# A change to a kernel

A Trainium2 kernel in raw Bass. Each change is traced through the code before it is run; then its result is given, and at the end why.

## The inputs

The reference program's inputs, by name, type and shape:

~~~text
x: float32 [32, 128, 128]
ctx_1024: float32 [32, 128, 128]
mask_Bx1xSxS2_ff0: float32 [32, 1, 128, 128]
mask_Bx1xSxS2_ik1: int32 [32, 1, 128, 128]
L0_xattn_wo_w: float32 [128, 128]
L0_xattn_wo_b: float32 [128]
L0_ffn_Wr: float32 [128, 8]
L0_ffn_br: float32 [8]
L0_ffn_W1: float32 [8, 128, 512]
L0_ffn_b1: float32 [8, 512]
L0_ffn_W2: float32 [8, 512, 128]
L0_ffn_b2: float32 [8, 128]
L1_xattn_wq: float32 [128, 128]
L1_xattn_wk: float32 [128, 128]
L1_xattn_wv: float32 [128, 128]
L1_xattn_wo: float32 [128, 128]
L1_xattn_bq: float32 [128]
L1_xattn_bk: float32 [128]
L1_xattn_bv: float32 [128]
L1_xattn_bo: float32 [128]
L1_ffn_clip_x: float32 [1]
L1_ffn_clip_down: float32 [1]
L1_ffn_w_gate: float32 [352, 128]
L1_ffn_w_up: float32 [352, 128]
L1_ffn_w_down: float32 [128, 352]
L2_xattn_Wq: float32 [128, 128]
L2_xattn_bq: float32 [128]
L2_xattn_Wk: float32 [128, 128]
L2_xattn_bk: float32 [128]
L2_xattn_Wv: float32 [128, 128]
L2_xattn_bv: float32 [128]
L2_xattn_Wo: float32 [128, 128]
L2_xattn_bo: float32 [128]
L2_ffn_slot_init: float32 [64, 128]
L2_ffn_slot_scale: float32 [64, 1]
L2_ffn_w1: float32 [64, 256]
L2_ffn_b1: float32 [64]
L2_ffn_w2: float32 [64, 64]
L2_ffn_b2: float32 [64]
L2_ffn_gru_wih: float32 [384, 128]
L2_ffn_gru_whh: float32 [384, 128]
L2_ffn_gru_bih: float32 [384]
L2_ffn_gru_bhh: float32 [384]
L2_ffn_wv: float32 [128, 128]
L2_ffn_bv: float32 [128]
L2_ffn_wo: float32 [128, 128]
L2_ffn_bo: float32 [128]
L2_ffn_tau: float32 [1]
L3_xattn_Wq: float32 [128, 1024]
L3_xattn_Wkv: float32 [128, 2048]
L3_xattn_Wout: float32 [1024, 128]
L3_xattn_bout: float32 [128]
L3_ffn_sw1: float32 [128, 256]
L3_ffn_sw2: float32 [128, 256]
L3_ffn_sw3: float32 [256, 128]
L3_ffn_ew1: float32 [8, 128, 256]
L3_ffn_ew2: float32 [8, 128, 256]
L3_ffn_ew3: float32 [8, 256, 128]
L3_ffn_rw: float32 [128, 8]
L3_ffn_rb: float32 [8]
~~~

## The kernel

This version passes the check below. Parts that the changes do not touch are left out, as marked.

~~~python
from contextlib import ExitStack
import concourse.bass as bass
import numpy as np
from concourse import mybir
F32 = mybir.dt.float32
BF16 = mybir.dt.bfloat16
F16 = mybir.dt.float16
I32 = mybir.dt.int32
ALU = mybir.AluOpType
ACT = mybir.ActivationFunctionType
AX = mybir.AxisListType.X
RMAX = bass.bass_isa.ReduceOp.max
P = 128
B, S, D = 32, 128, 128
G = 4
NG = B // G
T = G * S
H = 16
DH = D // H
DH3 = 64
IC3 = H * DH3 // P
BLK = 8
NU = G * H // BLK
# ... lines 24 to 29 left out
NC1 = len(CH1)
SLOTS, TOPS, HR = 64, 8, 64
EPS = 1e-5
MAGIC = 1.5 * 2.0 ** 23
QMAX = 127.0
NEG = -1.0e30
W_COLS = [("ident", 128), ("wo0", 128), ("wr0", E0), ("b2_0", 128),
# ... lines 37 to 41 left out
R_COLS = [("br0", E0), ("wo_b0", D), ("bv1", D), ("bo1", D), ("bv2", D), ("bo2", D), ("b2s", SLOTS),
          ("bih", 3 * D), ("bhh", 3 * D), ("bvs", D), ("bos", D), ("bout3", D), ("rb3", E3),
          ("clip_x", 1), ("clip_down", 1), ("tau", 1)]
def places(cols):
    at, out = 0, {}
    for name, n in cols:
        out[name] = (at, n)
        at += n
    return out, at
W_AT, W_N = places(W_COLS)
R_AT, R_N = places(R_COLS)
NT = 2 * T // P + E0 - 1
NQ = (NT + 3) // 4
PB = 2 * G
NP = NG // 2
NT0 = 2 * PB * S // P + E0 - 1
NQ0 = (NT0 + 3) // 4
NWS = 4
WT0 = 2 * HID0 + C0
TURN = NWS * WT0
TURN_BACK = TURN + NT0 * D
BACK = TURN_BACK + 12 * D
CONST = BACK + 2 * G * D
RANK_CONST = P + 24 + 8
GATE_T = CONST + RANK_CONST
INDEX = GATE_T + T
# ... lines 68 to 70 left out
SHARED = 4 * IC3 * D
# ... lines 72 to 77 left out
def build(nc, x_d, ctx_d, ctxT_d, mask0_d, mask1_d, w_d, r_d, rank_d, we0_d, we3_d, big3_d, wg_d, wu_d, wd_d, out_d):
    with ExitStack() as stack:
        def sb(name, shape, dt=F32):
            return stack.enter_context(nc.sbuf_tensor(name, shape, dt))
        def sem(name):
            return stack.enter_context(nc.semaphore(name))
# ... lines 84 to 96 left out
        half = sb("half", [P, G])
# ... lines 98 to 139 left out
        ps = stack.enter_context(nc.psum_tensor("ps", [P, 8, 512], F32))
        def W(name, p=P):
            a, n = W_AT[name]
            return w[0:p, a:a + n]
        def R(name):
            a, n = R_AT[name]
            return rows[:, a:a + n]
        def row_bcast(name, n):
            return R(name).unsqueeze(1).to_broadcast([P, n, R_AT[name][1]])
        def tiles(k, n=D):
            return ps[:, k, 0:G * n].rearrange("p (b n) -> p b n", b=G)
        ident = W("ident")
# ... lines 152 to 159 left out
        xs_d = [nc.dram_tensor(f"sorted_in_{g}", (NT0 * P, D), F32).ap() for g in range(NP)]
        ys_d = [nc.dram_tensor(f"sorted_out_{g}", (NT0 * P, D), F32).ap() for g in range(NP)]
        class Sorting:
            def __init__(self, const, index, batches, tiles):
                self.batches, self.tiles = batches, tiles
                self.fillable = batches * S // P
                self.tri = big[:, const:const + P]
                self.iota = big[0:1, const + P:const + P + tiles]
                self.fills = big[:, const + P + 24:const + P + 24 + self.fillable]
                self.idx = big[:, index:index + 2 * batches].bitcast(I32)
                self.gab = big[:, index + 2 * batches:index + 4 * batches]
                self.tile_e = big[0:1, index + 4 * batches:index + 4 * batches + tiles].bitcast(I32)
# ... lines 172 to 179 left out
        h_d = [nc.dram_tensor(f"hidden_{g}", (P, NC1, T), F32).ap() for g in range(NG)]
# ... lines 181 to 195 left out
        def isem(name):
            s = sem(name)
            counted.append(s)
            return s
# ... lines 200 to 239 left out
        def attention_sems(n, names):
            return {name: isem(f"{name}_{n}") for name in names}
# ... lines 242 to 256 left out
        def linker(v, semaphore):
            count = [0]
            def link(m):
                count[0] += 1
                m.then_inc(semaphore, 1)
                v.wait_ge(semaphore, count[0])
            return link
        def layernorm_stats_dve(v, f, n, x_number):
            if x_number:
                v.wait_ge(f.x_ready, x_number)
            for b in range(G):
                m = v.bn_stats(f.st[:, b, :], f.x[:, b, :])
            m.then_inc(f.ln_stats, 1)
            v.wait_ge(f.ln_stats, n)
            for b in range(G):
                m = v.bn_aggr(f.mv[:, b, :], f.st[:, b, :])
            m.then_inc(f.ln_mean, 1)
            v.wait_ge(f.ln_mean, n)
            v.tensor_scalar(f.ve[:, :], f.mv[:, :, 1], EPS, None, ALU.add).then_inc(f.ln_var, 1)
        def layernorm_pool(g, f, n):
            g.wait_ge(f.ln_var, n)
            g.tensor_tensor(f.rs[:, :], f.ve[:, :], half[:, :], ALU.pow).then_inc(f.ln_rstd, 1)
        def layernorm_apply_dve(v, f, n):
            v.wait_ge(f.ln_rstd, n)
            for b in range(G):
                m = v.tensor_scalar(f.y[:, b, :], f.x[:, b, :], f.mv[:, b, 0:1], f.rs[:, b:b + 1], ALU.subtract,
                                    ALU.mult)
            m.then_inc(f.y_ready, 1)
        def router_pe(pe, wr, bank, rows_T):
            for b in range(G):
                m = pe.matmul(ps[:, bank, b * E0:(b + 1) * E0], rows_T[:, b * S:(b + 1) * S], wr, start=True, stop=True)
            m.then_inc(moe["logits"], 1)
        def router_dve(v, link, bias, sel, bank=7, n=1):
# ... lines 290 to 307 left out
        def router_gates_dve(v, link, sel, gate, n=1):
            v.wait_ge(moe["gate_exp"], n)
            link(v.tensor_tensor(gate, gate, sel, ALU.mult))
            link(v.tensor_reduce(gs[:, G:2 * G], gate, AX, ALU.add))
            link(v.reciprocal(gs[:, 2 * G:3 * G], gs[:, G:2 * G]))
            v.tensor_tensor(gate, gate, gs[:, 2 * G:3 * G].unsqueeze(2).to_broadcast([P, G, E0]),
                            ALU.mult).then_inc(moe["gates"], 1)
            v.wait_ge(moe["gates"], n)
        def router_act(a, gate, n=1):
            a.wait_ge(moe["shifted"], n)
            a.activation(gate, lg[:, :, :], ACT.Exp).then_inc(moe["gate_exp"], 1)
        def sorted_order(tiles):
            order = []
            for t in range(tiles + 2):
                if t < tiles and t % 4 == 0:
                    order.insert(max(0, len(order) - 2), ("turn", t // 4))
                if t < tiles:
                    order.append(("hidden", t))
                if t >= 2:
                    order.append(("output", t - 2))
                    if (t - 2) % 4 == 3 or t - 2 == tiles - 1:
                        order.append(("back", (t - 2) // 4))
            return order
        def quad(q, tiles=NT):
            return 4 * q, min(4 * q + 4, tiles)
        def rank_pe(pe, sort, picked, bank, n_sel):
            n = sort.batches
            pe.wait_ge(moe["sel"], n_sel)
            pe.matmul(ps[:, bank, 0:(n + 1) * E0], sort.tri, picked.rearrange("p b e -> p (b e)"), start=True, stop=False)
            for b in range(n):
                m = pe.matmul(ps[:, bank, (b + 1) * E0:(n + 1) * E0].rearrange("p (b e) -> p b e", e=E0), ones[:, :],
                              picked[:, b:b + 1, :].to_broadcast([P, n - b, E0]), start=False, stop=(b == n - 1))
            m.then_inc(moe["rank"], 1)
# ... lines 341 to 379 left out
        with nc.Block() as block:
# ... lines 381 to 395 left out
            def _(g):
                g.memset(ones[:, :], 1.0)
                g.memset(half[:, :], -0.5)
                g.memset(hmax[:, :], 0.0)
                g.memset(va[:, :, :, :], 0.0).then_inc(setup_g, 1)
                g.wait_ge(setup_g, 1)
                g.memset(h_all[:, 13:15, :].rearrange("p a t -> p (a t)")[:, 0:G * H * (DH + 1)]
                         .rearrange("p (n d) -> p n d", d=DH + 1)[:, :, DH:DH + 1], 1.0)
                g.memset(va[:, :, :, DH:DH + 1], 1.0).then_inc(setup_g, 1)
            @block.vector
            def _(v):
# ... lines 407 to 411 left out
                v.wait_ge(small_loaded, 16 * n_small)
                v.tensor_copy(identb[:, :], ident).then_inc(w_rounded, 1)
                for t in range(7):
                    m, n = (P, FF1) if t == 6 else (CH1[t % 3][1], D)
# ... lines 416 to 430 left out
                    else:
                        for c, (at, mc) in enumerate(CH1):
                            v.tensor_copy(wdq[0:mc, c, :], pw[0:mc, c * P:(c + 1) * P])
                v.tensor_scalar(hT[:, 7, 0:P], ident, sc[:, 0:1], None, ALU.mult).then_inc(diag_ready, 1)
                v.wait_ge(scales_psum, 1)
                v.tensor_copy(dscB[:, :], ps[:, 7, 0:P])
# ... lines 437 to 473 left out
            def _(a):
                a.wait_ge(small_loaded, 16 * n_small)
                a.activation(sc[:, 6:7], R("clip_x"), ACT.Sigmoid)
                a.activation(sc[:, 7:8], R("clip_down"), ACT.Sigmoid)
        first, last = counted[0].num, counted[-1].num
        assert [s.num for s in counted] == list(range(first, last + 1))
        def next_iteration():
            nc.gpsimd.dma_reset(range(moe["scattered"].num, moe["gathered"].num + 1))
            nc.gpsimd.sem_clear(range(first, last + 1))
            nc.all_engine_barrier()
        def mask0_add(v, out, scores, mask):
            return v.tensor_tensor(out, scores, mask.unsqueeze(1).to_broadcast([P, BLK, S]), ALU.add)
        def mask1_clip(v, out, scores, mask):
            return v.scalar_tensor_tensor(out, scores, -100.0, mask.unsqueeze(1).to_broadcast([P, BLK, S]),
                                          ALU.max, ALU.min)
        ORDER = [(layer, g) for layer in range(2) for g in range(NG)]
        NST = len(ORDER)
        NUN = NST * NU
        TILES_AT = [34 + 17 * p for p in range(NP)]
        TILES_LEN = 17
        TILE_PLACES = (0, 1, 2, 2)
        def stream(j):
            return ORDER[j] if 0 <= j < NST else (None, None)
# ... lines 497 to 508 left out
        def tiles_at(place, n):
            return [tile_table[(place, n, i)] for i in range(len(TILE_PLACES)) if (place, n, i) in tile_table]
# ... lines 511 to 538 left out
        def x_group(g):
            return x_all[:, bass.ds(g * G, G), :]
        front.y, late.y, last_ln.y = front_y, y, y
        with nc.Block() as block:
# ... lines 543 to 562 left out
                def load_weights(k):
                    g, t = divmod(k, NT0)
                    if t == 0 or k < NWS:
                        sp.wait_ge(moe["tiles"], g + 1)
                    if k >= NWS:
                        sp.wait_ge(moe["expert"], k - NWS + 1)
                    e = sp.value_load(sort0[g].tile_e[:, t:t + 1], min_val=0, max_val=E0 - 1)
                    sp.dma_start(ws0[:, k % NWS, :], we0_d[bass.ds(e, 1), :, :].rearrange("e p n -> p (e n)"))\
                        .then_inc(weights_loaded[k % NWS], 16)
                def load_sorted(g):
                    sp.wait_ge(moe["scattered"], 16 * 2 * PB * (g + 1))
                    if g:
                        sp.wait_ge(moe["xT_psum"], NQ0 * g)
                    sp.dma_start(xs0[:, :, :], xs_d[g].rearrange("(t p) d -> p t d", p=P))\
                        .then_inc(moe["sorted_loaded"], 16)
# ... lines 578 to 602 left out
            def _(pe):
                aux_read = []
                def aux(reader):
                    if aux_read:
                        pe.wait_ge(*aux_read[-1])
                    aux_read.append(reader)
                def turn_y(f, n, reader):
                    pe.wait_ge(f.y_ready, n)
                    aux(reader)
                    for b in range(G):
                        m = pe.transpose(ps[:, 6, b * P:(b + 1) * P], f.y[:, b, :], ident)
                    m.then_inc(f.yT_psum, 1)
# ... lines 615 to 639 left out
                def work(place, n):
# ... lines 641 to 686 left out
                    if layer == 0 and here == (0, 4):
                        pe.wait_ge(moe["gates"], g + 1)
                        aux((moe["gateT"], g + 1))
                        for b in range(G):
                            m = pe.transpose(ps[0:E0, 6, b * S:(b + 1) * S], gates0[g % 2][:, b, :], ident)
                        m.then_inc(moe["gateT_psum"], 1)
                    layer, g = stream(j - 3)
# ... lines 694 to 713 left out
                for n in range(NUN + 2 * NU):
# ... lines 715 to 734 left out
                    if 0 <= n - 1 < NUN:
                        p = n - 1
                        for k in range(BLK):
# ... lines 738 to 741 left out
                            m = pe.transpose(ps[:, 2 + k // 4, (k % 4) * S:(k % 4 + 1) * S],
                                             pb[:, p % 2, k * S:(k + 1) * S], ident)
                            if k % 4 == 3:
                                m.then_inc(s["transposed"], 1)
# ... lines 746 to 763 left out
                    if 0 <= n - 3 < NUN:
                        pe.wait_ge(s["o_read"], n - 2)
                        for i in range(2):
                            m = pe.transpose(ps[:, 4, (2 + i) * P:(3 + i) * P], ou[:, i * S:(i + 1) * S], ident)
                        m.then_inc(s["o_turned"], 1)
                    work(2, n)
# ... lines 770 to 858 left out
                def pow_(f, n):
                    layernorm_pool(g_, f, n)
                def values(j, g):
                    g_.wait_ge(loaded[j % 2], loaded_by[j])
                    if j >= 2:
                        g_.wait_ge(s["pv"], NU * (j - 1))
                    g_.tensor_copy(vas[j % 2][:, :, :, 0:DH].rearrange("p b h d -> p (b h) d"),
                                   ctx[:, :, :].rearrange("p b (h d) -> p (b h) d", h=H)).then_inc(v_pool, 1)
# ... lines 867 to 907 left out
            def _(v):
                link = linker(v, router_steps)
                def stats(f, g, n):
                    f.x = x_group(g)
                    layernorm_stats_dve(v, f, n, 0)
                def apply(f, g, n):
                    f.x = x_group(g)
                    layernorm_apply_dve(v, f, n)
                def queries(j, there, heads_mask):
                    v.wait_ge(*there)
                    if j >= 2:
                        v.wait_ge(s["scores"], NU * (j - 1))
                    for i in range(4):
                        m = v.tensor_scalar(qms[j % 2][:, i, :], qT[:, :], heads_mask[:, i:i + 1], None, ALU.mult)
                    m.then_inc(s["q_ready"], 1)
                def tile(g, kind, t):
                    k = NT0 * g + t
                    if kind == "hidden" and k % 2:
                        v.wait_ge(moe["hid_psum"], k + 1)
                        if k >= 4:
                            v.wait_ge(moe["expert"], k - 3)
                        for c in range(C0):
                            m = v.tensor_scalar(hT[:, k % 4, c * P:(c + 1) * P], ps[:, 5, c * P:(c + 1) * P],
                                                b1_0[:, k % NWS, c:c + 1], 0.0, ALU.add, ALU.max)
                        m.then_inc(moe["hid_dve"], 1)
# ... lines 933 to 947 left out
                def work(place, n):
# ... lines 949 to 1003 left out
                    if layer == 1 and here == (3, 1):
                        v.wait_ge(last_ln.y_ready, g + 1)
                        y3 = y[:, :, :].rearrange("p b d -> p (b d)")
                        v.tensor_copy(h_all[:, g * NC1, :], y3)
                        v.tensor_reduce(ymax[:, g:g + 1], y3, AX, ALU.max, apply_absolute_value=True)
                    layer, g = stream(j - 2)
# ... lines 1010 to 1050 left out
                        layer, g = stream(j)
                        b = u // 2
                        if u == 0:
                            v.wait_ge(*((mask_ready, g + 1) if layer else (loaded[j % 2], loaded_by[j])))
                        v.wait_ge(s["scores"], n + 1)
                        if n >= 2:
                            v.wait_ge(s["transposed"], 2 * (n - 1))
                        buf = pb[:, n % 2, :].rearrange("p (j k) -> p j k", k=S)
                        (mask1_clip if layer else mask0_add)(v, buf, ps[:, 0:2, :].rearrange("p a (j k) -> p (a j) k", k=S),
                                                             masks[j % 2][:, b, :]).then_inc(s["masked"], 1)
                        v.wait_ge(s["masked"], n + 1)
                        if n >= 2:
                            v.wait_ge(s["exps"], 2 * (n - 1))
                        v.tensor_reduce(nm[:, n % 2, :], buf, AX, ALU.max, negate=True).then_inc(s["maxed"], 1)
                    work(1, n)
                    if 0 <= n - 1 < NUN:
                        p = n - 1
                        v.wait_ge(s["transposed"], 2 * p + 2)
                        if p >= 2:
                            v.wait_ge(s["pv"], p - 1)
                        v.tensor_copy(pt[:, p % 2, 4 * S:8 * S], ps[:, 3, :]).then_inc(s["p_lo"], 1)
                    work(2, n)
                    work(3, n)
        next_iteration()
        xq = [pt[:, 0, n * 256:(n + 1) * 256].bitcast(BF16) for n in range(2)]
        xqT = [pt[:, 1, n * 256:(n + 1) * 256].bitcast(BF16) for n in range(2)]
        FF_ORDER = list(range(1, NG)) + [0]
        spread = hT[:, 7, 0:P]
        with nc.Block() as block:
            @block.sync
            def _(sp):
                sp.dma_start(big[:, 0:SLOTS3], big3_d).then_inc(large_loaded, 16)
                sp.dma_start(big[:, CONST3:INDEX3], rank_d).then_inc(large_loaded, 16)
                for j, g in enumerate(FF_ORDER):
                    if g:
                        sp.wait_ge(moe["hid_dve"], (j + 1) * NC1)
                        sp.dma_start(h_d[g][:, 0:NC1 - 1, :], h_all[:, g * NC1:g * NC1 + NC1 - 1, :]).then_inc(h_stored, 16)
                        sp.dma_start(h_d[g][0:CH1[-1][1], NC1 - 1, :], h_all[0:CH1[-1][1], g * NC1 + NC1 - 1, :])\
                            .then_inc(h_stored, 16)
                sp.wait_ge(large_loaded, 16 * (n_large + 2))
                sp.wait_ge(h_stored, 32 * (NG - 1))
            @block.tensor
            def _(pe):
                t_out = ps[:, 7, 0:256].bitcast(BF16)
                def spread_max(n):
                    pe.wait_ge(max_spread, n)
                    pe.transpose(ps[:, 6, 0:P], spread, ident).then_inc(max_turned, 1)
                def turn(j):
                    pe.wait_ge(front.y_ready, j + 1)
                    if j:
                        pe.wait_ge(front.yT_ready, j)
                    for b in range(G):
                        m = pe.transpose(t_out[:, b * P:(b + 1) * P], xq[j % 2][:, b * D:(b + 1) * D], identb[:, :])
                    m.then_inc(front.yT_psum, 1)
                spread_max(1)
                turn(0)
                for j in range(NG):
                    pe.wait_ge(front.yT_ready, j + 1)
                    for c, (at, m) in enumerate(CH1):
                        if j:
                            pe.wait_ge(moe["silu"], (j - 1) * NC1 + c + 1)
                            pe.wait_ge(moe["hid_dve"], (j - 1) * NC1 + c + 1)
                        pe.matmul(ps[0:m, c, :], wgq[:, at:at + m], xqT[j % 2], start=True, stop=True)
                        pe.matmul(ps[0:m, 3 + c, :], wuq[:, at:at + m], xqT[j % 2], start=True, stop=True)\
                            .then_inc(moe["hid_psum"], 1)
                    if j + 1 < NG:
                        turn(j + 1)
                spread_max(2)
            @block.scalar
            def _(a):
                def scaled(j):
                    source = h_all[:, FF_ORDER[j] * NC1, :]
                    a.activation(source, source, ACT.Identity, scale=sc[:, 11:12], bias=sc[:, 12:13]).then_inc(x_copied, 1)
                def rounded(j):
                    a.wait_ge(quantised, j + 1)
                    if j >= 2:
                        a.wait_ge(front.yT_psum, j - 1)
                    a.activation(xq[j % 2], h_all[:, FF_ORDER[j] * NC1, :], ACT.Identity, bias=sc[:, 13:14])\
                        .then_inc(front.y_ready, 1)
                def turned(j):
                    a.wait_ge(front.yT_psum, j + 1)
                    if j >= 2:
                        a.wait_ge(moe["hid_psum"], (j - 1) * NC1)
                    a.activation(xqT[j % 2], ps[:, 7, 0:256].bitcast(BF16), ACT.Copy).then_inc(front.yT_ready, 1)
                a.wait_ge(scales, 1)
                scaled(0)
                scaled(1)
                rounded(0)
                turned(0)
                a.wait_ge(scales, 2)
                for j in range(NG):
                    if j + 2 < NG:
                        scaled(j + 2)
                    if j + 1 < NG:
                        rounded(j + 1)
                    for c, (at, m) in enumerate(CH1):
                        if c == NC1 - 1 and j + 1 < NG:
                            turned(j + 1)
                        a.wait_ge(moe["hid_psum"], j * NC1 + c + 1)
                        if j:
                            a.wait_ge(moe["hid_dve"], (j - 1) * NC1 + c + 1)
                        a.activation(hT[0:m, c, :], ps[0:m, c, :], ACT.Silu, scale=gsc[0:m, c:c + 1])\
                            .then_inc(moe["silu"], 1)
                a.activation(sc[:, 14:15], sc[:, 6:7], ACT.Exp)
            @block.vector
            def _(v):
                link = linker(v, steps)
                def spread_max(n, parts):
                    link(v.tensor_reduce(sc[:, 8:9], parts, AX, ALU.max))
                    v.tensor_scalar(spread, ones[:, :], sc[:, 8:9], None, ALU.mult).then_inc(max_spread, 1)
                    v.wait_ge(max_turned, n)
                    link(v.tensor_reduce(sc[:, 9:10], ps[:, 6, 0:P], AX, ALU.max))
                    link(v.tensor_scalar(sc[:, 10:11], sc[:, 9:10], 1.0 / QMAX, sc[:, 5 + n:6 + n], ALU.mult, ALU.mult))
                    v.reciprocal(sc[:, 11:12], sc[:, 10:11]).then_inc(scales, 1)
                def clipped(j):
                    source = h_all[:, FF_ORDER[j] * NC1, :]
                    v.wait_ge(x_copied, j + 1)
                    v.tensor_scalar(source, source, MAGIC + QMAX, MAGIC - QMAX - 1.0, ALU.min, ALU.max).then_inc(quantised, 1)
                v.memset(sc[:, 12:13], MAGIC)
                v.memset(sc[:, 13:14], -MAGIC)
                spread_max(1, ymax[:, :])
                v.tensor_scalar(gsc[:, :], gsc[:, :], sc[:, 10:11], None, ALU.mult)
                v.tensor_scalar(usc[:, :], usc[:, :], sc[:, 10:11], None, ALU.mult).then_inc(scales, 1)
                v.wait_ge(scales, 2)
                clipped(0)
                for j, g in enumerate(FF_ORDER):
                    if j + 1 < NG:
                        clipped(j + 1)
                    for c, (at, m) in enumerate(CH1):
                        v.wait_ge(moe["silu"], j * NC1 + c + 1)
                        v.scalar_tensor_tensor(h_all[0:m, g * NC1 + c, :], ps[0:m, 3 + c, :], usc[0:m, c:c + 1],
                                               hT[0:m, c, :], ALU.mult, ALU.mult).then_inc(moe["hid_dve"], 1)
                    for c, (at, m) in enumerate(CH1):
                        v.wait_ge(moe["hid_dve"], j * NC1 + c + 1)
                        i = v.tensor_reduce(hmax[0:m, g * NC1 + c:g * NC1 + c + 1], h_all[0:m, g * NC1 + c, :], AX, ALU.max,
                                            apply_absolute_value=True)
                link(i)
                spread_max(2, hmax[:, :])
                link(v.tensor_scalar(dscB[:, :], dscB[:, :], sc[:, 10:11], None, ALU.mult))
        next_iteration()
        FILL = 3
        L2_AT = [[NU * g + u if g < FILL else NU * FILL + 2 * NU * (g - FILL) + 2 * u for u in range(NU)] for g in range(NG)]
        L3_AT = [[L2_AT[FILL][0] + 1 + 2 * IC3 * g + 2 * c for c in range(IC3)] for g in range(NG)]
        ROW_AT = [[at[2 * b + 1] + (4 if g == FILL - 1 else 3) for b in range(G)] for g, at in enumerate(L2_AT)]
        SLOT_AT = [10, 22, 41, 57, 73, 89, 105, 121]
        MOE_AT = [at[IC3 - 1] + 4 for at in L3_AT]
        FIRST = -16
        units = sorted([(L2_AT[g][u], 2, g, u) for g in range(NG) for u in range(NU)] +
                       [(L3_AT[g][c], 3, g, c) for g in range(NG) for c in range(IC3)])
        unit_at = {hs: n for n, (hs, _, _, _) in enumerate(units)}
        number = {unit[1:]: n for n, unit in enumerate(units)}
        TAIL = units[-1][0] + 5
        QK_AT, V_AT, OUT_AT = {}, {}, {}
        for g in range(NG):
            for c, at in enumerate(L3_AT[g]):
                QK_AT[at - 3] = (g, c)
                V_AT[at - 2] = (g, c)
                if c % 2:
                    OUT_AT[at + (4 if (g, c) != (NG - 1, IC3 - 1) else 3)] = (g, c)
        def find(times, hs):
            for g, at in enumerate(times):
                if at == hs:
                    return g
            return None
        def pro_at(hs, offset):
            return find([at[0] + offset for at in L2_AT], hs)
        def slot_at(hs, offset):
            return find([at + offset for at in SLOT_AT], hs)
        def moe_at(hs, offset):
            return find([at + offset for at in MOE_AT], hs)
        BANK_T, BANK_PV, BANK_A, BANK_B, BANK_X, BANK_Z = range(2, 8)
        NSH = G
        NTILE = NSH + NT
        WINDOW = 16
        TABLE = [(0, 0, "hidden", 0), (0, 2, "hidden", 1), (1, 1, "hidden", 2), (2, 0, "hidden", 3), (2, 2, "turn", 0),
# ... lines 1226 to 1229 left out
        TAIL_TABLE = [(i // 2, 2 * (i % 2), "hidden", i) for i in range(NTILE)]
        TAIL_TABLE += [((NSH + 4 * q) // 2 - 1, 2, "turn", q) for q in range(NQ)]
        TAIL_WINDOW = 10
# ... lines 1233 to 1238 left out
        GATHER_AT = [start + len(window[g]) + 2 for g, start in enumerate(tiles_from)]
        LAST = GATHER_AT[-1] + 6
        def ends_quad(i):
            return i in (NSH - 1, NTILE - 1) or (i >= NSH and (i - NSH) % 4 == 3)
        def quad_of(i):
            return 0 if i < NSH else 1 + (i - NSH) // 4
# ... lines 1245 to 1263 left out
        TAIL_BANKS = [BANK_X, 0, 1, BANK_T]
        x_bank, x_before, z_bank, z_before = {}, {}, {}, {}
        MOE_FROM = tiles_from[0]
        alternating = [n for n, unit in enumerate(units) if unit[0] < MOE_FROM]
        def score_bank(n):
            return BANK_X if n in alternating and n % 2 else 0
        def score_bank_free(n):
            before = [k for k in range(n) if score_bank(k) == score_bank(n)]
            return before[-1] + 1 if before else 0
        x_before_moe = [n for n in alternating if n % 2][-1] + 1
        x_last = {BANK_X: (att_b["exps"], 2 * x_before_moe), 0: (att_b["exps"], 2 * len(units)), 1: (att_b["exps"], 2 * len(units)), BANK_T: (att_b["p_lo"], len(units))}
        z_last = {BANK_Z: (att_b["exps"], 2 * x_before_moe), BANK_A: (att_b["k3_col"], NG * IC3)}
        uses = 0
        for hs, place, item in order:
# ... lines 1278 to 1288 left out
        def tile_items(place, hs):
            return pe_items.get((hs, place), ())
        def evacuations(place, hs):
            return act_items.get((hs, place), ())
        def hidden_rows(place, hs):
            return dve_items.get((hs, place), ())
        def slot512(n, count=1):
            return h_all[:, n:n + count, :].rearrange("p a t -> p (a t)")
        def by_batch(buf):
            return buf.rearrange("p (b d) -> p b d", b=G)
# ... lines 1299 to 1304 left out
        hbuf = h_all[:, 2:5, :]
        hq = spare[:, :, :].rearrange("p a t -> p (a t)").bitcast(BF16)[:, 0:NC1 * T]\
            .rearrange("p (c t) -> p c t", c=NC1)
        y_s = by_batch(slot512(5))
        yT_s = slot512(6)
# ... lines 1310 to 1339 left out
        n2 = dict(att_b)
        with nc.Block() as block:
            @block.sync
            def _(sp):
                def load_weights(k):
                    g, t = divmod(k, NT)
                    if t == 0 or k < NW3:
                        sp.wait_ge(moe["tiles"], g + 1)
                    if k >= NW3:
                        gb, tb = divmod(k - NW3, NT)
                        sp.wait_ge(moe["expert"], NTILE * gb + NSH + tb + 1)
                    e = sp.value_load(sort3[g].tile_e[:, t:t + 1], min_val=0, max_val=E0 - 1)
                    sp.dma_start(ws3[:, k % NW3, :], we3_d[bass.ds(e, 1), :, :].rearrange("e p n -> p (e n)"))\
                        .then_inc(weights_loaded[k % NW3], 16)
                for hs in range(FIRST, LAST + 1):
                    g = pro_at(hs, -12)
                    if g:
                        sp.wait_ge(quantised, 6 * g)
                        sp.dma_start(hbuf[:, 0:NC1 - 1, :], h_d[g][:, 0:NC1 - 1, :]).then_inc(h_loaded, 16)
                        sp.dma_start(hbuf[0:CH1[-1][1], NC1 - 1, :], h_d[g][0:CH1[-1][1], NC1 - 1, :]).then_inc(h_loaded, 16)
                    g = pro_at(hs, -8)
                    if g:
# ... lines 1362 to 1400 left out
            def _(pe):
                read_a, read_b = [], []
                def bank_a(reader):
                    if read_a:
                        pe.wait_ge(*read_a[-1])
                    read_a.append(reader)
                def bank_b(reader):
                    if read_b:
                        pe.wait_ge(*read_b[-1])
                    read_b.append(reader)
                def turn_y(f, n):
                    pe.wait_ge(f.y_ready, n)
                    bank_b((f.yT_ready, n))
                    for b in range(G):
                        m = pe.transpose(ps[:, BANK_B, b * P:(b + 1) * P], f.y[:, b, :], ident)
                    m.then_inc(f.yT_psum, 1)
                def tile(g, kind, i):
# ... lines 1418 to 1423 left out
                    if kind == "turn":
                        first, end = quad(i)
                        pe.wait_ge(moe["sorted_loaded"], 16 * (g + 1))
                        for j in range(first, end):
                            m = pe.transpose(ps[:, bank, (j - first) * P:(j - first + 1) * P], xs3[:, j, :], ident)
                        m.then_inc(moe["xT_psum"], 1)
                    if kind == "hidden":
# ... lines 1431 to 1433 left out
                        else:
                            pe.wait_ge(moe["xT"], NQ * g + t // 4 + 1)
                            pe.wait_ge(weights_loaded[sw % NW3], 16 * (sw // NW3 + 1))
                            weights, rows_T = w3[:, sw % NW3], xsT3[t // 4 % 3][:, (t % 4) * P:(t % 4 + 1) * P]
                        for half in range(2):
                            for c in range(C3):
                                m = pe.matmul(ps[:, bank, (2 * half + c) * P:(2 * half + c + 1) * P],
                                              weights[:, half, c, :], rows_T, start=True, stop=True)
                        m.then_inc(moe["hid_psum"], 1)
                    if kind == "output":
# ... lines 1444 to 1453 left out
                def work(place, hs):
# ... lines 1455 to 1498 left out
                    if g is not None and place == 0:
                        pe.wait_ge(quantised, 6 * (g + 1))
                        bank_b((n2["down_read"], g + 1))
                        for b in range(G):
                            for c, (at, m) in enumerate(CH1):
                                j = pe.matmul(ps[:, BANK_B, b * D:(b + 1) * D], hq[0:m, c, b * S:(b + 1) * S],
                                              wdq[0:m, c, :], start=(c == 0), stop=(c == NC1 - 1))
                        j.then_inc(down_psum, 1)
                    g = pro_at(hs, -3)
# ... lines 1508 to 1538 left out
                    if g is not None and place == 2:
# ... lines 1540 to 1544 left out
                        for q in range(2):
                            m = pe.transpose(ps[:, BANK_B, 256 + q * P:256 + (q + 1) * P],
                                             alpha[:, 2 * q:2 * q + 2, :].rearrange("p b s -> p (b s)"), ident)
                        m.then_inc(slot["in_psum"], 1)
                    g = slot_at(hs, 5)
# ... lines 1550 to 1567 left out
                    if g is not None and place == 0:
                        pe.wait_ge(slot["new"], g + 1)
                        bank_b((slot["newT"], g + 1))
                        for q in range(2):
                            m = pe.transpose(ps[:, BANK_B, q * P:(q + 1) * P], hnew[:, q, :], ident)
                        m.then_inc(slot["newT_psum"], 1)
                    if g is not None and place == 2:
# ... lines 1575 to 1619 left out
                def values(hs):
                    p = unit_at.get(hs - 2)
                    if p is not None:
# ... lines 1623 to 1627 left out
                        if layer == 2:
# ... lines 1629 to 1631 left out
                            for k in range(BLK):
                                i, a = divmod(k, 4)
                                m = pe.matmul(ps[32 * a:32 * a + DH, BANK_PV, i * S:(i + 1) * S],
                                              vas[g % 2][:, b, BLK * c + k, 0:DH], pt[:, p % 2, k * S:(k + 1) * S],
                                              start=True, stop=True)
                        else:
                            pe.wait_ge(n2["v_row"], IC3 * g + t + 1)
                            for b in range(G):
                                for a in range(2):
                                    k = G * a + b
                                    m = pe.matmul(ps[64 * a:64 * a + 64, BANK_PV, b * S:(b + 1) * S],
                                                  v3[t % 2][:, b * D + a * DH3:b * D + (a + 1) * DH3],
                                                  pt[:, p % 2, k * S:(k + 1) * S], start=True, stop=True)
                        m.then_inc(n2["pv"], 1)
                for hs in range(FIRST, LAST + 1):
# ... lines 1647 to 1649 left out
                        bank = score_bank(n)
                        if score_bank_free(n):
                            pe.wait_ge(n2["exps"], 2 * score_bank_free(n))
                        if layer == 2:
                            b, c = divmod(t, 2)
                            if c == 0:
                                pe.wait_ge(n2["q_ready"], G * g + b + 1)
                                if g:
                                    pe.wait_ge(n2["k_col"], g)
                            for k in range(BLK):
                                i, a = divmod(k, 2)
                                at = 32 * (2 * c + a)
                                m = pe.matmul(ps[:, bank + a, i * S:(i + 1) * S], qm[at:at + 32, i, b * S:(b + 1) * S],
                                              keys[g % 2][at:at + 32, b * S:(b + 1) * S], start=True, stop=True)
                        else:
                            pe.wait_ge(n2["q_col"], IC3 * g + t + 1)
                            pe.wait_ge(n2["k3_col"], IC3 * g + t + 1)
                            for b in range(G):
                                for a in range(2):
                                    m = pe.matmul(ps[:, bank + a, b * S:(b + 1) * S],
                                                  q3[t % 2][64 * a:64 * a + 64, b * S:(b + 1) * S],
                                                  k3[t % 2][64 * a:64 * a + 64, b * S:(b + 1) * S], start=True, stop=True)
                        m.then_inc(n2["scores"], 1)
                    work(0, hs)
                    p = unit_at.get(hs - 1)
                    for half in range(2):
                        if p is not None:
                            pe.wait_ge(n2["p_normed"], 2 * p + 1 + half)
                            if half:
                                pe.wait_ge(n2["p_hi"], p + 1)
                            elif p:
                                pe.wait_ge(n2["p_lo"], p)
                            for k in range(4):
                                m = pe.transpose(ps[:, BANK_T, k * S:(k + 1) * S],
                                                 pb[:, p % 2, (4 * half + k) * S:(4 * half + k + 1) * S], ident)
                            m.then_inc(n2["transposed"], 1)
                        if half == 0:
                            values(hs)
                            work(1, hs)
                    work(2, hs)
            @block.scalar
            def _(a):
                def tile(g, kind, i):
                    bank = x_bank.get((g, kind, i))
                    if kind == "turn":
                        first, end = quad(i)
                        a.wait_ge(moe["xT_psum"], NQ * g + i + 1)
                        if NQ * g + i >= 3:
                            last = min(NT, 4 * (i - 3) + 4) if i >= 3 else None
                            a.wait_ge(moe["hid_psum"], NTILE * g + NSH + last if last is not None
                                      else NTILE * (g - 1) + NSH + min(NT, 4 * (i - 3 + NQ) + 4))
                        a.activation(xsT3[i % 3][:, 0:(end - first) * P], ps[:, bank, 0:(end - first) * P], ACT.Copy)\
                            .then_inc(moe["xT"], 1)
                    if kind == "hidden":
                        k = NTILE * g + i
                        a.wait_ge(moe["hid_psum"], k + 1)
                        if k >= 2:
                            a.wait_ge(moe["hid_dve"], k - 1)
                        a.activation(u3[k % 2], ps[:, bank, 0:2 * P], ACT.Tanh, scale=0.5).then_inc(moe["silu"], 1)
                    if kind == "back":
# ... lines 1710 to 1716 left out
                def copy_yT(f, n, out):
                    a.wait_ge(f.yT_psum, n)
                    a.activation(out, ps[:, BANK_B, :], ACT.Copy).then_inc(f.yT_ready, 1)
                def work(place, hs):
# ... lines 1721 to 1784 left out
                    if g is not None and place in (1, 2):
                        half = place - 1
                        a.wait_ge(slot["oT_psum"], 2 * g + half + 1)
                        a.activation(outT.rearrange("p (q a t) -> p a q t", q=2, a=2)[:, half],
                                     ps[:, BANK_B, 0:2 * S].rearrange("p (q t) -> p q t", q=2), ACT.Copy)\
                            .then_inc(slot["oT"], 1)
# ... lines 1791 to 1805 left out
                for hs in range(FIRST, LAST + 1):
                    n, p = unit_at.get(hs), unit_at.get(hs - 1)
                    for half in range(2):
                        if n is not None:
                            if half == 0:
                                a.wait_ge(n2["maxed"], n + 1)
                                if n >= 2:
                                    a.wait_ge(n2["transposed"], 2 * (n - 1))
                            for k in range(4):
                                e = 4 * half + k
                                m = a.activation(pb[:, n % 2, e * S:(e + 1) * S], ps[:, score_bank(n) + half, k * S:(k + 1) * S], ACT.Exp,
                                                 bias=nm[:, n % 2, e:e + 1], accum_out=sums[:, 8 * (n % 2) + e:8 * (n % 2) + e + 1])
                            m.then_inc(n2["exps"], 1)
                        if half == 0:
                            if p is not None:
                                a.wait_ge(n2["transposed"], 2 * p + 1)
                                if p >= 2:
                                    a.wait_ge(n2["pv"], p - 1)
                                a.activation(pt[:, p % 2, 0:4 * S], ps[:, BANK_T, :], ACT.Copy).then_inc(n2["p_hi"], 1)
                            work(1, hs)
                    p = unit_at.get(hs - 2)
                    if p is not None:
                        _, layer, g, t = units[p]
                        a.wait_ge(n2["pv"], p + 1)
                        if layer == 2:
                            k = NU * g + t
                            if k >= 4:
                                a.wait_ge(n2["row_psum"], (k - 4) // 2 + 1)
                            a.activation(ous[t % 4], ps[:, BANK_PV, 0:2 * S], ACT.Copy).then_inc(n2["o_read"], 1)
                        else:
                            k = IC3 * g + t
                            if g and t < 3:
                                a.wait_ge(n2["out_psum"], IC3 // 2 * g)
                            elif t >= 3:
                                a.wait_ge(n2["out_psum"], IC3 // 2 * g + (t - 3) // 2 + 1)
                            a.activation(oT3[t % 3], ps[:, BANK_PV, :], ACT.Copy).then_inc(n2["o_read"], 1)
                    work(2, hs)
            @block.gpsimd
            def _(g_):
                def pow_(f, n):
                    layernorm_pool(g_, f, n)
                def add_bias(f, g, bias):
                    g_.wait_ge(f.y_ready, g + 1)
                    g_.tensor_tensor(x_group(g), x_group(g), row_bcast(bias, G), ALU.add).then_inc(n2["bias_" + bias], 1)
                def norm(n, half):
                    g_.wait_ge(n2["sums_turned"], 2 * n + half + 1)
                    p4 = pb[:, n % 2, 4 * half * S:4 * (half + 1) * S].rearrange("p (k s) -> p k s", k=4)
                    r4 = rcs[:, 8 * (n % 2) + 4 * half:8 * (n % 2) + 4 * half + 4]
                    g_.tensor_tensor(p4, p4, r4.unsqueeze(2).to_broadcast([P, 4, S]), ALU.mult).then_inc(n2["p_normed"], 1)
                for hs in range(FIRST, LAST + 1):
                    n, p = unit_at.get(hs), unit_at.get(hs - 1)
# ... lines 1857 to 1908 left out
            def _(v):
# ... lines 1910 to 1912 left out
                def stats(f, g):
                    f.x = x_group(g)
                    layernorm_stats_dve(v, f, g + 1, 0)
                def apply(f, g):
                    f.x = x_group(g)
                    layernorm_apply_dve(v, f, g + 1)
                def quantise(g, n):
                    block, kind = divmod(n, 3)
                    m, c0, c1_ = ((P, 0, NC1 - 1), (CH1[-1][1], NC1 - 1, NC1))[block]
                    h = (hbuf if g else h_all)[0:m, c0:c1_, :]
                    if n == 0:
# ... lines 1924 to 2133 left out
                def hs_rows():
                    return hs_c[:, :].unsqueeze(1).to_broadcast(both)
                def sums_inv(n, half):
                    at = 8 * (n % 2) + 4 * half
                    v.wait_ge(n2["exps"], 2 * n + half + 1)
                    if n >= 2:
                        v.wait_ge(n2["p_normed"], 2 * (n - 2) + half + 1)
                    v.reciprocal(rcs[:, at:at + 4], sums[:, at:at + 4]).then_inc(n2["sums_turned"], 1)
                for hs in range(FIRST, LAST + 1):
# ... lines 2143 to 2155 left out
                    if p is not None:
                        v.wait_ge(n2["transposed"], 2 * p + 2)
                        if p >= 2:
                            v.wait_ge(n2["pv"], p - 1)
                        v.tensor_copy(pt[:, p % 2, 4 * S:8 * S], ps[:, BANK_T, :]).then_inc(n2["p_lo"], 1)
                    work(2, hs)
        next_iteration()
        with nc.Block() as block:
            @block.sync
            def _(sp):
                sp.wait_ge(out_stored, 16 * NG)
def pack(parts, names, height):
    return np.concatenate([np.asarray(parts[name], np.float32).reshape(height, -1) for name, _ in names], axis=1)
def kernel(**inputs):
# ... lines 2170 to 2172 left out
    def col(v):
        return v.reshape(-1, 1)
    def pad(v):
        return np.concatenate([v, np.zeros((P - v.shape[0], v.shape[1]), v.dtype)], axis=0)
    def head_rows(v):
        out = np.zeros((P, 4, D), np.float32)
        for block in range(4):
            for k in range(4):
                at = (4 * block + k) * DH
                out[32 * k:32 * k + DH, block, :] = v[at:at + DH, :]
        return out.reshape(P, 4 * D)
    h_of = np.arange(P) // DH % 4
    head = (h_of[:, None] == np.arange(4)[None, :]).astype(np.float32)
    below = np.tile((np.arange(E0)[None, :] < np.arange(E0)[:, None]).astype(np.float32).reshape(1, -1), (P, 1))
    parts = {
# ... lines 2188 to 2196 left out
        "slot": np.tile(a["L2_ffn_slot_init"], (2, 1)), "slot_scale": np.tile(a["L2_ffn_slot_scale"], (2, 1)),
# ... lines 2198 to 2207 left out
    def down(v, chunks):
        return v.reshape(v.shape[0], chunks, P, v.shape[2]).transpose(2, 0, 1, 3).reshape(P, -1)
    inner = IC3 * P
    steps = np.concatenate([np.arange(24), P * np.arange(8)]).astype(np.float32)
    arrays = {
# ... lines 2213 to 2215 left out
        "rank": np.concatenate([np.triu(np.ones((P, P), np.float32), 1), np.tile(steps, (P, 1))], axis=1),
# ... lines 2217 to 2227 left out
    args = [nc.dram_tensor(f"in_{k}", v.shape, mybir.dt.from_np(v.dtype), kind="ExternalInput").ap()
            for k, v in arrays.items()]
    out = nc.dram_tensor("out", (B, S, D), F32, kind="ExternalOutput").ap()
# ... lines 2231 to 2234 left out
~~~

## The check

Each version is built for the chip and then run in the instruction-level simulator with its race detector on. The run must end, and the outputs must be finite and agree with the reference within bounds. A version can fail by a data race, a semaphore race, a deadlock, NaN or inf, wrong values, a read of memory that it has not written, or a refusal by the build. The simulator fills memory that was never written with NaN and refuses most reads of bytes that still belong to an earlier tile. The race detector takes semaphore waits and drains, with what follows from them, as order. Queue order serves between TensorE's matmuls and transposes, except in the row-tile case below; on another engine it does not order a compute instruction's write after an earlier compute instruction's read, whatever the distance. It also counts as data races, when nothing orders them, two engines on one PSUM bank and 32-partition quadrant, reads included; two matmuls from different row tiles of one tiling mode into one bank and quadrant; and two Pool instructions in which different Q7 cores both read or both write the same 16 partitions, the cores being counted from each operand's start partition. A wait on an engine's compute instruction covers its earlier compute instructions. Most reads of SBUF or PSUM bytes last written under another tensor's name are refused, padding included.

## Change 1, to the kernel above

~~~diff
--- before.py
+++ after.py
@@ -1075,6 +1075,7 @@
         xq = [pt[:, 0, n * 256:(n + 1) * 256].bitcast(BF16) for n in range(2)]
         xqT = [pt[:, 1, n * 256:(n + 1) * 256].bitcast(BF16) for n in range(2)]
         FF_ORDER = list(range(1, NG)) + [0]
+        IDLE_B = 3
         spread = hT[:, 7, 0:P]
         with nc.Block() as block:
             @block.sync
@@ -1102,7 +1103,11 @@
                     for b in range(G):
                         m = pe.transpose(t_out[:, b * P:(b + 1) * P], xq[j % 2][:, b * D:(b + 1) * D], identb[:, :])
                     m.then_inc(front.yT_psum, 1)
+                def idle_work(count):
+                    for k in range(count):
+                        pe.matmul(ps[:, 7, 256 + k % 2 * P:256 + (k % 2 + 1) * P], ident, ident, start=True, stop=True)
                 spread_max(1)
+                idle_work(IDLE_B * NC1)
                 turn(0)
                 for j in range(NG):
                     pe.wait_ge(front.yT_ready, j + 1)
@@ -1113,6 +1118,7 @@
                         pe.matmul(ps[0:m, c, :], wgq[:, at:at + m], xqT[j % 2], start=True, stop=True)
                         pe.matmul(ps[0:m, 3 + c, :], wuq[:, at:at + m], xqT[j % 2], start=True, stop=True)\
                             .then_inc(moe["hid_psum"], 1)
+                        idle_work(IDLE_B)
                     if j + 1 < NG:
                         turn(j + 1)
                 spread_max(2)
@@ -1189,6 +1195,7 @@
                 link(v.tensor_scalar(dscB[:, :], dscB[:, :], sc[:, 10:11], None, ALU.mult))
         next_iteration()
         FILL = 3
+        IDLE_C = 3
         L2_AT = [[NU * g + u if g < FILL else NU * FILL + 2 * NU * (g - FILL) + 2 * u for u in range(NU)] for g in range(NG)]
         L3_AT = [[L2_AT[FILL][0] + 1 + 2 * IC3 * g + 2 * c for c in range(IC3)] for g in range(NG)]
         ROW_AT = [[at[2 * b + 1] + (4 if g == FILL - 1 else 3) for b in range(G)] for g, at in enumerate(L2_AT)]
@@ -1674,11 +1681,15 @@
                     p = unit_at.get(hs - 1)
                     for half in range(2):
                         if p is not None:
-                            pe.wait_ge(n2["p_normed"], 2 * p + 1 + half)
                             if half:
                                 pe.wait_ge(n2["p_hi"], p + 1)
                             elif p:
                                 pe.wait_ge(n2["p_lo"], p)
+                            if half == 0 and hs < L3_AT[0][0]:
+                                for k in range(IDLE_C):
+                                    pe.matmul(ps[:, BANK_PV, 256 + k % 2 * P:256 + (k % 2 + 1) * P], ident, ident,
+                                              start=True, stop=True)
+                            pe.wait_ge(n2["p_normed"], 2 * p + 1 + half)
                             for k in range(4):
                                 m = pe.transpose(ps[:, BANK_T, k * S:(k + 1) * S],
                                                  pb[:, p % 2, (4 * half + k) * S:(4 * half + k + 1) * S], ident)
~~~

### Trace

1. Hunks in order.
- `IDLE_B = 3`: a constant.
- Feed-forward block, TensorE: `idle_work` writes `ps[:, 7, 256:384]` and `ps[:, 7, 384:512]` alternately, `ident` as both operands, no semaphore. It is called with `3 * NC1` between `spread_max(1)` and `turn(0)`.
- `idle_work(3)` follows each gate/up matmul pair, bank 7 again.
- `IDLE_C = 3`: a constant.
- Last attention block, TensorE: the `p_normed` wait moves below the `p_hi`/`p_lo` waits. Three matmuls into `ps[:, BANK_PV, 256:512]` come between them when `half == 0` and `hs < L3_AT[0][0]`.

2. Operands. `ident` is an fp32 [128,128] SBUF slice. Each output is 128 fp32 columns inside one 512-column bank, the highest ending at 512. `ident` is loaded and read in the first block, before the barriers. The operands are legal, written and in bounds.

3. The first call, `idle_work(3 * NC1)`. NC1 is `len(CH1)`, and CH1 is defined in left-out lines. The banks `c` and `3 + c`, with 6 and 7 in other use, bound it at 3, and `CH1[t % 3]` fits 3, so nine matmuls. Who else touches bank 7? ScalarE's `turned(0)` reads `ps[:, 7, 0:256]` after `a.wait_ge(front.yT_psum, 1)`. That increment sits on the last transpose of `turn(0)`, issued after the idle matmuls. The Trainium skill, "TensorE: Matmul & The Clock Gate", states that matmuls start and end in program order. The wait therefore covers all nine. The earlier read of `ps[:, 7, 0:P]` into `dscB` lies before `next_iteration()`.

4. Loop, j = 0. TensorE passes `pe.wait_ge(front.yT_ready, 1)`, so `turned(0)` is complete. For c = 0, 1, 2 the pairs raise `hid_psum` to 1, 2, 3, each followed by three bank-7 writes. `turn(1)` follows and raises `yT_psum` to 2. ScalarE's `turned(1)` waits `yT_psum >= 2`, which covers the nine idle matmuls of j = 0.

5. Can the idle matmuls of trip j overlap `turned(j)` or `turned(j + 1)`? At j = 1 the loop head waits `yT_ready >= 2`, the increment of `turned(1)` itself. At j = 4 the head waits `yT_ready >= 5` (`turned(4)` done). `turned(5)` waits `yT_psum >= 6`, raised by `turn(5)` after the idle work of j = 4. At j = 7 the head waits `yT_ready >= 8` and no `turned(8)` exists. VectorE reads only banks 3 to 6 here. Every ScalarE read of bank 7 is fenced on both sides.

6. Values in bank 7. `t_out` holds columns 0:256 and the idle writes hold 256:512. `start=True` clears written-bits over the bank but not data, according to the Trainium skill, "PSUM — Partial Sum Buffer". The transposes overwrite, so `xqT` is unchanged.

7. Range of the last hunk. `range(2, 8)` gives BANK_PV = 3. NU = 4·16/8 = 8. `L2_AT[3][0] = 24` and `L3_AT[0][0] = 25`. Units at hs 0 to 24 are all layer 2 and number p = hs. With `p = unit_at.get(hs - 1)` the idle matmuls run for hs = 1 to 24, p = 0 to 23.

8. Who reads bank 3 there? ScalarE at its step hs takes `p = unit_at.get(hs - 2)`, waits `n2["pv"] >= p + 1`, copies `ps[:, BANK_PV, 0:2 * S]` on all 128 partitions and raises `o_read`. TensorE's `values(hs)` writes unit hs − 2 after the half-0 transposes. At hs = 1 and 2 no read of a unit can have begun, because `pv` first reaches 1 in `values(2)`, after those idle matmuls.

9. hs = 3, p = 2. `values(2)` has raised `pv` to 1, so ScalarE's copy of unit 0 is released, at the end of its step 2. What has TensorE waited for before the idle matmuls?
- Half 1 of step 2 waits `p_hi >= 2`, raised in ScalarE's step 2 at half 0, ahead of the copy.
- It also waits `p_normed >= 4`, which follows from `exps >= 4` of unit 1, ScalarE's step 1.
- The scores of unit 3 use `score_bank` BANK_X, last used by unit 1, so `score_bank_free` is 2 and the wait is `exps >= 4`.
- `pe.wait_ge(n2["p_lo"], 2)` is VectorE's copy after `transposed >= 4`, in its step 2.

None of these increments follows ScalarE's copy of unit 0.

10. The moved wait. `p_normed >= 5` needs `sums_turned >= 5`, hence `exps >= 5`, which ScalarE raises in step 2, half 0. That also precedes the copy, and the wait now stands after the idle matmuls. The move itself is harmless, since it still precedes the transposes of `pb` and adds no cycle.

11. The first printed wait that covers the copy is `p_hi >= 3` in half 1 of step 3, after the idle matmuls. The waits at the head of `values`, the loop head lines and most of `work` are left out. The head of `values(3)` comes after the idle matmuls in any case. On the printed lines, TensorE's write to `ps[:, 3, 256:384]` and ScalarE's read of `ps[:, 3, 0:256]` share bank 3 and all four quadrants with no order. The check counts this as a race despite the disjoint columns. On the printed lines alone, the pattern repeats at hs = 12 (unit 9) and hs = 24 (unit 21).

12. Forecast. The bank-7 work is closed by `yT_ready` and `yT_psum`. The bank-3 work lacks a wait on `o_read`, so a data race is expected between the idle matmul and the `ous` copy, from hs = 3 on. Values are not expected to fail earlier. The remaining doubt is a covering wait in the left-out lines.

Verdict before the run: it fails with a data race (chance of passing: 24 in 100).

### Result

The version failed with a data race.

~~~text
PsumBankConflict: PSUM bank conflict (core 0): PE WRITE(ps) and the earlier Activation READ(ps) both use PSUM bank 3, partitions 0-31, and nothing orders them: the earlier instruction is Activation instruction #1657 and engine PE is only synchronized with Activation instructions through #1652.
Prior Instruction I-25143 : ACT Activation wait:S[pv_a]>=1 out=[dt.float32@o_set:[[512, 128], [1, 256]]] in=[dt.float32@ps_set+1536:[[4096, 128], [1, 256]], 0, 1, 0] func=ActivationFunctionType.Copy  update:S[o_read_a]++1
Current Instruction I-17077 :  PE Matmult wait:S[p_lo_a]>=2 out=[dt.float32@ps_set+1792:[[4096, 128], [1, 128]]] in=[dt.float32@w_set:[[3230, 128], [1, 128]], dt.float32@w_set:[[3230, 128], [1, 128]]] start_tensor_calc=True stop_tensor_calc=True tile_size=(128, 128) tile_position=(0, 0) 
~~~

## Trying a fix

Steps 9 and 11 found this. The Activation read is the `ous` copy released by `pv_a` >= 1; the PE write follows `p_lo_a` >= 2 and knows Activation only through #1652, short of #1657. Before step hs writes bank 3, `o_read` must count unit hs - 3: p - 1.

~~~diff
--- before.py
+++ after.py
@@ -1687,4 +1687,6 @@
                                 pe.wait_ge(n2["p_lo"], p)
                             if half == 0 and hs < L3_AT[0][0]:
+                                if p >= 2:
+                                    pe.wait_ge(n2["o_read"], p - 1)
                                 for k in range(IDLE_C):
                                     pe.matmul(ps[:, BANK_PV, 256 + k % 2 * P:256 + (k % 2 + 1) * P], ident, ident,
~~~

Every copy of bank 3 whose `pv` has been raised is now complete before the idle matmuls, and the next copy needs `values(hs)`, which follows them. The copy waited for sits in ScalarE's step hs - 1 and its printed waits need only earlier TensorE work; half 1 already waits for a later ScalarE increment, `p_hi`. A cycle is therefore unlikely. The remaining risk is a reader of bank 3 in left-out lines that the first race hid. Chance of passing: 91 in 100.

The patched version passed the check.

The run confirms that the `o_read` wait closes the reported race; the patched version was not run on a chip. It cures the fault and keeps all the idle work, but these matmuls and the half-0 transposes can no longer overlap the copy. The forecast's "need only earlier TensorE work" holds of the copy's own printed waits, not of the whole step: `a.wait_ge(n2["maxed"], n + 1)` stands before the copy and needs VectorE too. No hunk was run alone.

## Why change 1 failed

Two engines on one PSUM bank and quadrant need an order even at disjoint columns; the check states this, as does the Trainium skill, "PSUM — Partial Sum Buffer". Before the change, `values` was the one printed writer of this bank in this block, behind left-out lines, likely an `o_read` wait.

On a chip (not run), an overlap in time raises `PSUM_COLLISION`, status 1004, and the reader mostly gets wrong data, by that page.

The trace in hindsight. Steps 9 and 11 decided it. Step 9's `score_bank` value rested on the left-out `tiles_from`; without alternation the wait is `exps >= 6`, still ahead of the copy. Step 3's NC1 = 3 was inferred, and step 2's load of `ident` is unprinted. The result settles step 12's doubt: no left-out wait covers the copy of unit 0. The patched version keeps the bank-7 work and the moved `p_normed` wait, in line with steps 3 to 6 and 10.

To carry over. When filler matmuls are added into unused columns of a PSUM bank, list every other engine's access to that bank and quadrant, and find the waits or drains that order each one, directly or through other engines, before or after the filler. Disjoint columns give no protection.
